# A change to a kernel

A Trainium2 kernel in Tile for eight cores. Each change is traced through the code before it is run; then its result is given, and at the end why.

## The inputs

From the reference program:

~~~python
kernel_name = 'mk_decoder_postln_d1_seqx_r8_688a04'
~~~

The reference program's inputs, by name, type and shape, before any split over the cores:

~~~text
x: bfloat16 [64, 64, 256]
ctx_2048: bfloat16 [64, 64, 256]
L0_attn_qn_g: bfloat16 [256]
L0_attn_qn_b: bfloat16 [256]
L0_attn_kvn_g: bfloat16 [256]
L0_attn_kvn_b: bfloat16 [256]
L0_attn_Wq: bfloat16 [256, 256]
L0_attn_bq: bfloat16 [256]
L0_attn_Wkv: bfloat16 [256, 512]
L0_attn_bkv: bfloat16 [512]
L0_attn_Wo: bfloat16 [256, 256]
L0_attn_bo: bfloat16 [256]
L0_attn_ln_g: bfloat16 [16]
L0_attn_ln_b: bfloat16 [16]
L0_xattn_w_in: bfloat16 [192, 64]
L0_xattn_b_in: bfloat16 [192]
L0_xattn_w_out: bfloat16 [64, 64]
L0_xattn_b_out: bfloat16 [64]
L0_xattn_w_ct: bfloat16 [64, 64]
L0_xattn_b_ct: bfloat16 [64]
L0_ffn_w_gate_up: bfloat16 [2048, 256]
L0_ffn_w_proj: bfloat16 [256, 1024]
~~~

## The kernel

This version passes the check below. Parts that the changes do not touch are left out, as marked.

~~~python
from contextlib import ExitStack
import ml_dtypes
import numpy as np
import concourse.bass as bass
import concourse.tile as tile
from concourse import mybir
ACT = mybir.ActivationFunctionType
ALU = mybir.AluOpType
AX = mybir.AxisListType
BF = mybir.dt.bfloat16
F32 = mybir.dt.float32
N_CORES = 8
def input_shard_spec():
    mesh = ("core_a", "core_b", "hbm")
    return {
        "x": (mesh, None, None),
        "ctx_2048": (mesh, None, None),
        "L0_ffn_w_gate_up": (mesh, None),
        "L0_ffn_w_proj": (None, mesh),
    }
def _consts():
    f = np.arange(128)
# ... lines 23 to 30 left out
    same = (f[:, None] // 16 == f[None, :] // 16).astype(np.float64)
# ... lines 32 to 52 left out
    on = np.ones((128, 64))
# ... lines 54 to 82 left out
    bf = np.concatenate(mats, axis=1).astype(ml_dtypes.bfloat16)
    return f32, bf, cg, cols
def kernel(tc, ins, outs):
    nc = tc.nc
# ... lines 87 to 90 left out
    cg_d = nc.inline_tensor(cg_np, name="cguard")
    with (
        tc.sbuf_pool(name="cst", bufs=1) as cp,
        tc.sbuf_pool(name="wk", bufs=2) as wk,
        tc.sbuf_pool(name="sm", bufs=4) as sm,
        tc.psum_pool(name="ps", bufs=2) as psS,
        tc.psum_pool(name="pg", bufs=1) as psG,
        tc.psum_pool(name="po", bufs=1) as psO,
        tc.psum_pool(name="pm", bufs=2) as psM,
        nc.allow_low_precision(reason="bf16 operands with fp32 accumulation"),
    ):
        def S():
            return psS.tile([128, 1024], F32, name="S", tag="S")
        def G():
            return psG.tile([128, 512], F32, name="G", tag="G")
        def O():
            return psO.tile([128, 512], F32, name="O", tag="O")
        def M(shape, dt=F32):
            return psM.tile(shape, dt, name="M", tag="M")
        onesf = cp.tile([128, 256], BF, name="ones")
        nc.vector.memset(onesf[:], 1.0)
        brow = cp.tile([128, 640], BF, name="brow")
        nc.vector.memset(brow[:].bitcast(F32), 0.0)
        r_bo = cp.tile([128, 256], BF, name="r_bo")
        nc.vector.memset(r_bo[:].bitcast(F32), 0.0)
        ones = onesf
        onec = cp.tile([128, 1], BF, name="onec")
        nc.vector.memset(onec[:], 1.0)
        epsc = cp.tile([128, 1], F32, name="epsc")
        nc.vector.memset(epsc[:], 1e-5)
        nhalf = cp.tile([128, 4], F32, name="nhalf")
        nc.vector.memset(nhalf[:], -0.5)
        dma = nc.sync.dma_start
        one = lambda ap: ap.rearrange("(o n) -> o n", o=1)
        xt = cp.tile([128, 4, 256], BF, name="xt")
        xv = ins["x"].rearrange("(t b) s d -> (b s) t d", b=2)
        dma(out=xt[:, 0:2, :], in_=xv[:, 0:2, :])
        cb = cp.tile([128, cb_np.shape[1]], BF, name="cb")
        c1 = cols["ident"][1]
        c2 = cols["sel"][0]
        dma(out=cb[:, 0:c1], in_=cb_d[:, 0:c1])
        vec = cp.tile([14, 128], BF, name="vec")
        nc.scalar.preload_act_table_set("natural_log_exp_and_others")
        for i, nm in enumerate(["qn_g", "qn_b", "kvn_g", "kvn_b"]):
            eng = nc.scalar if i < 2 else nc.sync
            eng.dma_start(out=vec[2 * i:2 * i + 2, :], in_=ins["L0_attn_" + nm].rearrange("(c p) -> c p", c=2))
        nc.gpsimd.dma_start(out=vec[8:10, :], in_=ins["L0_attn_bq"].rearrange("(c p) -> c p", c=2))
        nc.gpsimd.dma_start(out=vec[10:14, :], in_=ins["L0_attn_bkv"].rearrange("(c p) -> c p", c=4))
        wkv = cp.tile([128, 2, 512], BF, name="wkv")
        dma(out=wkv[:], in_=ins["L0_attn_Wkv"].rearrange("(c p) n -> p c n", c=2))
        wq = cp.tile([128, 2, 256], BF, name="wq")
        dma(out=wq[:], in_=ins["L0_attn_Wq"].rearrange("(c p) n -> p c n", c=2))
        dma(out=cb[:, c1:c2], in_=cb_d[:, c1:c2])
        gb16 = cp.tile([16, 2], BF, name="gb16")
        nc.gpsimd.dma_start(out=gb16[:, 0:1], in_=ins["L0_attn_ln_g"].rearrange("(n o) -> n o", o=1))
        nc.gpsimd.dma_start(out=gb16[:, 1:2], in_=ins["L0_attn_ln_b"].rearrange("(n o) -> n o", o=1))
        cf = cp.tile([128, cf_np.shape[1]], F32, name="cf")
        dma(out=cf[:], in_=cf_d[:, :])
        dma(out=cb[:, c2:], in_=cb_d[:, c2:])
        dma(out=xt[:, 2:4, :], in_=xv[:, 2:4, :])
        bdn = cp.tile([64, 5, 64], BF, name="bdn")
# ... lines 152 to 158 left out
        wo = cp.tile([128, 2, 256], BF, name="wo")
        dma(out=wo[:], in_=ins["L0_attn_Wo"].rearrange("(c p) n -> p c n", c=2))
        wsh = cp.tile([128, 768], BF, name="wsh")
# ... lines 162 to 165 left out
        enc = cp.tile([128, 4, 256], BF, name="enc")
        dma(out=enc[:], in_=ins["ctx_2048"].rearrange("(t b) s d -> (b s) t d", b=2))
        C = lambda nm: cb[:, cols[nm][0]:cols[nm][1]]
# ... lines 169 to 182 left out
        r_bout = cp.tile([128, 128], BF, name="r_bout")
        nc.vector.memset(r_bout[:].bitcast(F32), 0.0)
        bx = cp.tile([128, 5, 2, 64], BF, name="bx")
        binq, bink, binv, bout, bctr = (bx[:, i].rearrange("p u f -> p (u f)") for i in range(5))
        def ln_stats(src_list, tag):
            n = len(src_list)
            st = sm.tile([128, n, 6], F32, name="st" + tag, tag="st" + tag)
            mv = sm.tile([128, n, 2], F32, name="mv" + tag, tag="mv" + tag)
            for i, s in enumerate(src_list):
                nc.vector.bn_stats(out=st[:, i, :], in_=s)
            for i, s in enumerate(src_list):
                nc.vector.bn_aggr(out=mv[:, i, :], in_=st[:, i, :])
            return mv
        def rstd_pool(var, n, eps, tag):
            ve = sm.tile([128, n], F32, name="ve" + tag, tag="ve" + tag)
            nc.gpsimd.tensor_scalar(out=ve[:], in0=var, scalar1=eps, scalar2=1.0, op0=ALU.add, op1=ALU.mult)
            rs = sm.tile([128, n], F32, name="rs" + tag, tag="rs" + tag)
            nc.gpsimd.tensor_tensor(out=rs[:], in0=ve[:], in1=nhalf[:, 0:n], op=ALU.pow)
            return rs
        def rstd_act(var, n, tag):
            ve = sm.tile([128, n], F32, name="ve" + tag, tag="ve" + tag)
            nc.scalar.activation(out=ve[:], in_=var, func=ACT.Ln, bias=epsc[:, 0:1])
            rs = sm.tile([128, n], F32, name="rs" + tag, tag="rs" + tag)
            nc.scalar.activation(out=rs[:], in_=ve[:], func=ACT.Exp, scale=-0.5)
            return rs
        def ln_apply(dst, src, tag, act=False):
            mv = ln_stats([src], tag)
            rs = rstd_act(mv[:, :, 1], 1, tag) if act else rstd_pool(mv[:, :, 1], 1, 1e-5, tag)
            return nc.vector.tensor_scalar(out=dst, in0=src, scalar1=mv[:, 0, 0:1], scalar2=rs[:, 0:1],
                                           op0=ALU.subtract, op1=ALU.mult)
        vself, vx = [], []
        for i in range(2):
            v = cp.tile([128, 2, 16, 32], BF, name=f"vself{i}")
            vself.append(v)
            v = cp.tile([128, 4, 16, 32], BF, name=f"vx{i}")
            vx.append(v)
        for v in (vself[0], vself[1], vx[0], vx[1]):
            nc.gpsimd.memset(v[:].bitcast(F32), 0.0)
        xn = cp.tile([128, 4, 256], BF, name="xn")
        x1 = cp.tile([128, 4, 256], BF, name="x1")
        x2 = cp.tile([128, 4, 256], BF, name="x2")
        vecT = cp.tile([128, 14], F32, name="vecT")
        vecb = cp.tile([128, 14], BF, name="vecb")
        gpar = cp.tile([128, 2, 2], F32, name="gpar")
        bdt = cp.tile([128, 5, 128], BF, name="bdt")
        nc.gpsimd.memset(bdt[:].bitcast(F32), 0.0)
        wqs = cp.tile([128, 2, 256], BF, name="wqs")
        wkvs = cp.tile([128, 2, 512], BF, name="wkvs")
        marks = {}
        wrm = psO.tile([128, 512], F32, name="O", tag="O")
        def warm(rhs, n):
            w = int(rhs.shape[-1])
            for _ in range(n):
                nc.tensor.matmul(wrm[:, 0:w], lhsT=onesf[:, 0:128], rhs=rhs, start=True, stop=True)
        def setup_vec():
            pv = M([128, 14], BF)
            nc.tensor.transpose(pv[:], vec[:], ident[0:14, 0:14])
            nc.vector.tensor_copy(out=vecT[:], in_=pv[:])
            nc.vector.tensor_copy(out=vecb[:], in_=pv[:])
            for c in range(2):
                nc.vector.tensor_scalar(out=wkvs[:, c, :], in0=wkv[:, c, :], scalar1=vecT[:, 4 + c:5 + c], scalar2=None,
                                        op0=ALU.mult)
            for c in range(2):
                nc.vector.tensor_scalar(out=wqs[:, c, :], in0=wq[:, c, :], scalar1=vecT[:, c:c + 1], scalar2=None,
                                        op0=ALU.mult)
        bcol = cp.tile([128, 6], BF, name="bcol")
        def setup_bias():
            pr = M([128, 6])
            nc.tensor.matmul(pr[:], lhsT=ident, rhs=vecb[:, 8:14], start=True, stop=False, skip_group_check=True)
            for j in (2, 3, 4, 5, 0, 1):
                w, v, fs = (wq, 2, 128 * j) if j < 2 else (wkv, 6, 128 * j - 256)
                for c in range(2):
                    nc.tensor.matmul(pr[:, j:j + 1], lhsT=w[:, c, fs:fs + 128], rhs=vecb[:, v + c:v + c + 1], start=False,
                                     stop=(j == 1 and c == 1), skip_group_check=True)
            nc.vector.tensor_copy(out=bcol[:], in_=pr[:])
        def setup_bo():
            pr = M([128, 256])
            for c in range(2):
                nc.tensor.matmul(pr[0:1, :], lhsT=bcol[:, 4 + c:5 + c], rhs=wo[:, c, :], start=(c == 0), stop=False)
            nc.tensor.matmul(pr[0:1, :], lhsT=onec[:], rhs=brow[:, 384:640], start=False, stop=True)
            nc.scalar.copy(out=r_bo[0:1, :], in_=pr[0:1, :])
        def setup_gb():
            pg = M([128, 2])
            nc.tensor.matmul(pg[:], lhsT=rep[0:16, :], rhs=gb16[:], start=True, stop=True)
            gbv = cp.tile([128, 2], F32, name="gbv")
            nc.vector.tensor_copy(out=gbv[:], in_=pg[:])
            g2b = cp.tile([128, 2], F32, name="g2b")
            nc.vector.tensor_scalar(out=g2b[:], in0=gbv[:], scalar1=gbv[:, 0:1], scalar2=None, op0=ALU.mult)
            for p in range(2):
                nc.vector.tensor_scalar(out=gpar[:, p, :], in0=g2b[:], scalar1=parm[:, p:p + 1], scalar2=None, op0=ALU.mult)
        state = {}
        chk = cp.tile([128, 8], F32, name="chk")
        cgt = cp.tile([128, 1152], BF, name="cgt")
        def check(c, z, rz):
            junk = wk.tile([128, 256], BF, name="junk")
            nc.vector.scalar_tensor_tensor(out=junk[:], in0=z, scalar=1.0, in1=rz, op0=ALU.mult, op1=ALU.mult,
                                           accum_out=chk[:, c:c + 1])
        wall = cp.tile([128, 8, 768], BF, name="wall")
        def weights():
            w3 = wsh[:].rearrange("p (g e) -> p g e", e=64)
            gs = cp.tile([128, 12], F32, name="gs")
# ... lines 284 to 286 left out
            gsb = cp.tile([128, 12], BF, name="gsb")
            nc.vector.tensor_scalar(out=gsb[:], in0=gs[:], scalar1=1.0 / 64.0, scalar2=None, op0=ALU.mult)
            nc.vector.tensor_scalar(out=gsb[:], in0=gsb[:], scalar1=1e-8, scalar2=None, op0=ALU.max)
            gt = cp.tile([128, 2, 12], F32, name="gt")
# ... lines 291 to 293 left out
            qa = cp.tile([128, 12, 64], BF, name="qa")
            qb = cp.tile([128, 12, 64], BF, name="qb")
            state["w"] = (w3, gt, gsb, qa, qb)
        def weights_q(e):
            w3, gt, gsb, qa, qb = state["w"]
            if True:
                g_ = slice(4 * e, 4 * e + 4)
                bc4 = lambda ap: ap[:, g_].rearrange("p (g o) -> p g o", o=1).broadcast_to([128, 4, 64])
                nc.vector.tensor_tensor(out=qa[:, g_], in0=w3[:, g_], in1=bc4(gt[:, 0, :]), op=ALU.is_gt)
                nc.vector.tensor_tensor(out=qb[:, g_], in0=w3[:, g_], in1=bc4(gt[:, 1, :]), op=ALU.is_lt)
                nc.gpsimd.tensor_tensor(out=qa[:, g_], in0=qa[:, g_], in1=qb[:, g_], op=ALU.subtract)
                nc.gpsimd.tensor_tensor(out=qa[:, g_], in0=qa[:, g_], in1=bc4(gsb[:]), op=ALU.mult)
            state["qf"] = qa[:].rearrange("p g e -> p (g e)")
        def weights_send():
# ... lines 308 to 315 left out
            wmine = cp.tile([128, 768], BF, name="wmine")
            nc.scalar.copy(out=wmine[:], in_=pw[:])
            with tc.collective(replica_groups=[list(range(8))], shared_outs=[wall[:]], sems=1) as cc:
                (recv,) = cc.sems
                cc.remote_dma_broadcast_einops(wall[:], wmine[:], remote_sem=recv, repeat="R p f -> S p R f")
                cc.wait_inc(recv, 16, acquire=[wall[:]])
        def setup_x():
            pb = M([128, 5, 64])
            for j in range(5):
                for u in range(2):
                    if j < 4:
                        nc.tensor.matmul(pb[64 * u:64 * u + 64, j, :], lhsT=bdn[:, j, :], rhs=ident[0:64, 0:64],
                                         start=True, stop=True)
                    else:
                        nc.tensor.matmul(pb[64 * u:64 * u + 64, j, :], lhsT=ident[0:64, 0:64], rhs=bdn[:, j, :],
                                         start=True, stop=True)
# ... lines 332 to 334 left out
            for u in range(2):
                nc.gpsimd.tensor_copy(out=bx[:, :, u, :], in_=brow[:, 0:320].rearrange("p (j f) -> p j f", j=5))
        def setup_bout():
            pv_ = M([128, 1])
            nc.tensor.matmul(pv_[:], lhsT=binv, rhs=onec[:], start=True, stop=True)
            bvc = cp.tile([128, 1], BF, name="bvc")
            nc.vector.tensor_copy(out=bvc[:], in_=pv_[:])
            pb2 = M([128, 128])
            nc.tensor.matmul(pb2[0:1, :], lhsT=bvc[:], rhs=bdt[:, 3, :], start=True, stop=False)
            nc.tensor.matmul(pb2[0:1, :], lhsT=onec[:], rhs=bout, start=False, stop=True)
            nc.vector.tensor_copy(out=r_bout[0:1, :], in_=pb2[0:1, :])
        def softmax_rows(sc, n, w, mul, neg, scale):
            v = lambda tl: tl[:].rearrange("p (h k) -> p h k", k=w)
            b = lambda st: st[:].rearrange("p (h o) -> p h o", o=1).broadcast_to([128, n, w])
            s_ = wk.tile([128, 1024], F32, name="gs_", bufs=1)
            mx = sm.tile([128, n], F32, name=f"gm{n}")
            pb = wk.tile([128, 1024], BF, name="gp_", bufs=1)
# ... lines 352 to 354 left out
            nc.vector.tensor_reduce(out=mx[:], in_=v(s_), axis=AX.X, op=ALU.max)
            nc.vector.tensor_tensor(out=v(s_), in0=v(s_), in1=b(mx), op=ALU.subtract)
            nc.scalar.activation(out=s_[:], in_=s_[:], func=ACT.Exp, scale=scale)
            nc.vector.tensor_reduce(out=mx[:], in_=v(s_), axis=AX.X, op=ALU.add)
            nc.vector.reciprocal(out=mx[:], in_=mx[:])
            nc.vector.tensor_tensor(out=v(pb), in0=v(s_), in1=b(mx), op=ALU.mult)
            return pb
        def self_scores_safe(P, qk, qm):
            cq = lambda o: cgt[:, o:o + 64].rearrange("p (o k) -> p o k", o=1).broadcast_to([128, 8, 64])
            def part(rp):
# ... lines 365 to 374 left out
                both = wk.tile([128, 512], F32, name="gboth")
                nc.vector.tensor_copy(out=both[:].rearrange("p (r n) -> p r n", r=2),
                                      in_=sc[:].rearrange("p (r n) -> p r n", r=2)[:, :, 0:256])
                return (lambda tl: tl[:, 512 * rp:512 * rp + 512].rearrange("p (h k) -> p h k", k=64),
                        both[:].rearrange("p (h k) -> p h k", k=64))
            pb = softmax_rows([part(0), part(1)], 16, 64, cq(0), cq(576), 0.25)
# ... lines 381 to 387 left out
        def x_score_safe(t, k):
# ... lines 389 to 407 left out
            P = wk.tile([128, 2, 320], BF, name="Px", tag="Px", bufs=10)
            nc.vector.tensor_copy(out=P[:], in_=st[:].rearrange("p (g n) -> p g n", g=2)[:, :, 0:320])
            Ps[k] = P
        def self_gen(t, safe=False):
            def bank():
                if t > 0 or safe:
                    return G()[:]
                return S()[:, 0:512]
            mv = ln_stats([xt[:, t, :]], "0")
            rs = rstd_act(mv[:, :, 1], 1, "0") if t < 2 else rstd_pool(mv[:, :, 1], 1, 1e-5, "0")
            nc.vector.tensor_scalar(out=xn[:, t, :], in0=xt[:, t, :], scalar1=mv[:, 0, 0:1],
                                    scalar2=rs[:, 0:1], op0=ALU.subtract, op1=ALU.mult)
            yield
            pt = M([128, 2, 128], BF)
            for c in range(2):
                nc.tensor.transpose(pt[:, c, :], xn[:, t, c * 128:(c + 1) * 128], ident)
            xT = wk.tile([128, 2, 128], BF, name="xT")
            (nc.scalar.copy if t < 2 else nc.vector.tensor_copy)(out=xT[:], in_=pt[:])
            msq = sm.tile([128, 1], F32, name="msq")
            nc.vector.scalar_tensor_tensor(out=msq[:], in0=mv[:, :, 0], scalar=mv[:, 0, 0:1], in1=mv[:, :, 1], op0=ALU.mult,
                                           op1=ALU.add)
            nc.vector.tensor_scalar(out=msq[:], in0=msq[:], scalar1=1e-24, scalar2=6.4e6, op0=ALU.max, op1=ALU.mult)
            erc = sm.tile([128, 1], BF, name="erc")
# ... lines 431 to 434 left out
            for j in (2, 3, 0, 1):
                w, fs = (wqs, 128 * j) if j < 2 else (wkvs, 128 * j - 256)
                for c in range(2):
                    nc.tensor.matmul(p4[:, j, :], lhsT=w[:, c, fs:fs + 128], rhs=xT[:, c, :], start=(j == 2 and c == 0),
                                     stop=False, skip_group_check=True)
            nc.tensor.matmul(p4, lhsT=ident, rhs=bcol[:, 0:4].rearrange("p (j o) -> p j o", o=1).broadcast_to([128, 4, 128]),
                             start=False, stop=True, skip_group_check=True)
            qb_ = wk.tile([128, 512], BF, name="qb_")
            nc.scalar.copy(out=qb_[:], in_=p)
            rc = wk.tile([128, 512], BF, name="rc")
            rsn = wk.tile([128, 512], BF, name="rsn")
# ... lines 446 to 454 left out
            for u in range(2):
                ps_ = slice(64 * u, 64 * u + 64)
                dst = vs[ps_, u].rearrange("p h c -> p (h c)").rearrange("p (n c) -> p n c", c=64)
                f = dst[:, :, 0:16]
                dst = bass.AP(f.tensor, f.offset, [list(f.ap[0]), [64, 8], [48, 2], [1, 16]])
                nc.scalar.copy(out=dst, in_=pvv[ps_].rearrange("p (n a d) -> p n a d", a=2, d=16))
            yield
            cps = bank()
            nc.tensor.matmul(cps, lhsT=mT, rhs=rc[:], start=True, stop=False)
            nc.tensor.matmul(cps, lhsT=mswT, rhs=rsn[:], start=False, stop=True)
            csb = wk.tile([128, 4, 128], BF, name="csb")
            csq = wk.tile([128, 4, 128], BF, name="csq")
# ... lines 467 to 474 left out
            lnv = sm.tile([128, 128], F32, name="lnv")
            nc.scalar.activation(out=lnv[:], in_=pvar[:], func=ACT.Ln)
            rst = sm.tile([128, 128], BF, name="rst")
            nc.scalar.activation(out=rst[:], in_=lnv[:], func=ACT.Exp, scale=-0.5)
            yield
            qk = wk.tile([128, 4, 128], BF, name="qk")
            qm = wk.tile([128, 2, 2, 128], BF, name="qm")
# ... lines 482 to 490 left out
            P = wk.tile([128, 4, 256], BF, name="P")
            if safe:
                self_scores_safe(P, qk, qm)
            for rp in range(0 if safe else 2):
                sc = S()
                for r in range(2):
# ... lines 497 to 499 left out
                for j in range(2):
                    for r in range(2):
                        rr = slice(64 * rp + 32 * r, 64 * rp + 32 * r + 32)
                        for b in range(2):
                            ts = slice(64 * b, 64 * b + 64)
                            nc.tensor.matmul(sc[64 * b:64 * b + 64, 512 * r + 128 * j:512 * r + 128 * j + 128],
                                             lhsT=qk[rr, 2 + j, ts], rhs=qm[rr, j, :, ts], start=False, stop=True,
                                             skip_group_check=True)
                pp = P[:, 2 * rp:2 * rp + 2, :]
                marks[t, "mask"] = nc.scalar.activation(out=pp, in_=sc[:].rearrange("p (r n) -> p r n", r=2)[:, :, 0:256], func=ACT.Exp, scale=0.25)
            yield
            P6 = P[:].rearrange("p r (j a q) -> p r j a q", j=2, a=2)
# ... lines 512 to 514 left out
            for b in range(2):
                for a in range(2):
                    for r in range(4):
                        nc.tensor.matmul(z4[32 * r:32 * r + 32, :, b, :], lhsT=osel[:, b, a, :],
                                         rhs=P6[:, r, :, a, :], start=(a == 0 and b == 0),
                                         stop=False, skip_group_check=True)
            for j in range(2):
                for b in range(2):
                    for a in range(2):
                        for r in range(4):
                            nc.tensor.matmul(o4[32 * r:32 * r + 32, j, b, :], lhsT=vs[:, b, 8 * j + 2 * r + a, :],
                                             rhs=P6[:, r, j, a, :], start=False, stop=(a == 1 and j == 1 and b == 1),
                                             skip_group_check=True)
            lnz = wk.tile([128, 256], F32, name="lnz")
            nc.scalar.activation(out=lnz[:], in_=zo[:, 256:512], func=ACT.Ln)
            rz = wk.tile([128, 256], F32, name="rz")
            nc.scalar.activation(out=rz[:], in_=lnz[:], func=ACT.Exp, scale=-1.0)
            aT = wk.tile([128, 2, 128], BF, name="aT")
            nc.vector.tensor_tensor(out=aT[:].rearrange("p j n -> p (j n)"), in0=zo[:, 0:256], in1=rz[:], op=ALU.mult)
            if not safe:
                check(t, zo[:, 256:512], rz[:])
            yield
            po = M([128, 256])
            nc.tensor.matmul(po[:], lhsT=ident, rhs=xt[:, t, :], start=True, stop=False)
            nc.tensor.matmul(po[:], lhsT=ones[:, 0:128], rhs=r_bo[:], start=False, stop=False)
            for c in range(2):
                nc.tensor.matmul(po[:], lhsT=aT[:, c, :], rhs=wo[:, c, :], start=False, stop=(c == 1))
            marks[t] = ln_apply(x1[:, t, :], po[:], "1", act=True)
            yield
        def x_prep(t):
            xx = x1[:, t, :]
            pqk = M([128, 2, 256])
            for j, b in enumerate((binq, bink)):
                nc.tensor.matmul(pqk[:, j, :], lhsT=bdt[:, j, :], rhs=xx, start=True, stop=False)
                nc.tensor.matmul(pqk[:, j, :], lhsT=b, rhs=ones[:], start=False, stop=True)
            qks = wk.tile([128, 2, 256], BF, name="qks")
            nc.scalar.copy(out=qks[:], in_=pqk[:])
            qm = wk.tile([128, 4, 256], BF, name="xqm")
            for i in range(4):
                if i < 3 or t == 0:
                    nc.vector.tensor_scalar(out=qm[:, i, :], in0=qks[:, 0, :], scalar1=quadm[:, i:i + 1], scalar2=None,
                                            op0=ALU.mult)
                else:
                    nc.gpsimd.tensor_scalar(out=qm[:, i, :], in0=qks[:, 0, :], scalar1=quadm[:, i:i + 1], scalar2=1.0,
                                            op0=ALU.mult, op1=ALU.mult)
            pvv = M([128, 2, 128])
            for c in range(2):
                nc.tensor.matmul(pvv[:, c, :], lhsT=xx[:, 128 * c:128 * c + 128], rhs=bdt[:, 2, :], start=True, stop=True)
            vs = vx[t % 2]
            fl = vs[:].rearrange("p c h k -> p (c h k)").rearrange("p (g k) -> p g k", k=128)
            src = pvv[:].rearrange("p c (g i d) -> p (c g) i d", i=4, d=8)
            def put(p0, p1, g0, s0, n):
                f = fl[p0:p1, g0:g0 + n]
                dst = bass.AP(f.tensor, f.offset, [list(f.ap[0]), [128, n], [40, 4], [1, 8]])
                nc.scalar.copy(out=dst, in_=src[p0:p1, s0:s0 + n])
            put(0, 128, 0, 0, 8)
            put(0, 64, 8, 4, 4)
            put(64, 128, 12, 0, 4)
            state[t] = (qks, qm, vs, [None] * 8)
        def x_score(t, k):
            qks, qm, vs, Ps = state[t]
            i, n = k // 2, k % 2
            sc = S()
            pe = k in (0, 4)
            if pe:
                for qd in range(2):
                    nc.tensor.matmul(sc[:, 512 * qd:512 * qd + 320], lhsT=ident, rhs=bandb, start=True, stop=False,
                                     skip_group_check=True)
            kw = dict(start=not pe, stop=True, skip_group_check=True)
            for qd in range(2):
                rr = slice(64 * n + 32 * qd, 64 * n + 32 * qd + 32)
                b = 512 * qd
                kb = lambda k_: qks[rr, 1, 64 * k_:64 * k_ + 64]
                nc.tensor.matmul(sc[0:64, b + 128:b + 320], lhsT=kb(2), rhs=qm[rr, i, 64:256], **kw)
                nc.tensor.matmul(sc[64:128, b:b + 192], lhsT=kb(1), rhs=qm[rr, i, 0:192], **kw)
                nc.tensor.matmul(sc[0:64, b:b + 128], lhsT=kb(0), rhs=qm[rr, i, 0:128], **kw)
                nc.tensor.matmul(sc[64:128, b + 192:b + 320], lhsT=kb(3), rhs=qm[rr, i, 128:256], **kw)
            P = wk.tile([128, 2, 320], BF, name="Px", tag="Px", bufs=10)
            state[t, "mask"] = nc.scalar.activation(out=P[:], in_=sc[:].rearrange("p (g n) -> p g n", g=2)[:, :, 0:320],
                                                    func=ACT.Exp, scale=8.0 ** -0.5)
            Ps[k] = P
            if pe:
                return
            pv4 = P[:].rearrange("p g (s q) -> p g s q", q=64)
            eng = nc.gpsimd if t > 0 and k in (1, 3, 5) else nc.vector
            eng.tensor_tensor(out=pv4, in0=pv4,
                                    in1=band.rearrange("p (o s) q -> p o s q", o=1).broadcast_to([128, 2, 5, 64]),
                                    op=ALU.mult)
        AVSEQ = [(0, 0, 128, 0, 0, 128), (1, 192, 320, 0, 128, 256), (2, 128, 192, 1, 64, 128), (3, 128, 192, 2, 128, 192)]
        def x_av(t, i):
            qks, qm, vs, Ps = state[t]
            if i == 0:
                state[t, "o"] = O()
            o = state[t, "o"]
            for den in range(2):
                base = 256 * den
                for s, (va, a, b, vo, qa, qb) in enumerate(AVSEQ):
                    for n in range(2):
                        for qd in range(2):
                            g = 2 * n + qd
                            P = Ps[2 * i + n]
                            lhsT = oxat[:, vo, i, :] if den else vs[:, va, 8 * n + 4 * qd + i, :]
                            nc.tensor.matmul(o[32 * g:32 * g + 32, base + qa:base + qb], lhsT=lhsT, rhs=P[:, qd, a:b],
                                             start=(s == 0 and i == 0 and den == 0), stop=(s == 3 and i == 3),
                                             skip_group_check=True)
        def x_post_a(t, safe=False):
            o = state[t, "o"]
            rz = wk.tile([128, 256], F32, name="rzx")
            lnz = wk.tile([128, 256], F32, name="lnzx")
            nc.scalar.activation(out=lnz[:], in_=o[:, 256:512], func=ACT.Ln)
            state[t, "rz"] = nc.scalar.activation(out=rz[:], in_=lnz[:], func=ACT.Exp, scale=-1.0)
            oT = wk.tile([128, 256], BF, name="oT")
            nc.vector.tensor_tensor(out=oT[:], in0=o[:, 0:256], in1=rz[:], op=ALU.mult)
            state[t, "oT"] = oT
            if not safe:
                check(4 + t, o[:, 256:512], rz[:])
        def x_post_b(t):
            pw_ = M([128, 256])
            nc.tensor.matmul(pw_[:], lhsT=r_bout[:], rhs=ones[:], start=True, stop=False)
            nc.tensor.matmul(pw_[:], lhsT=bdt[:, 3, :], rhs=state[t, "oT"][:], start=False, stop=True)
            y = wk.tile([128, 256], BF, name="y")
            nc.vector.scalar_tensor_tensor(out=y[:], in0=pw_[:], scalar=0.0, in1=enc[:, t, :], op0=ALU.max, op1=ALU.mult)
            state[t, "y"] = y
        def x_post_c(t):
            pc = M([128, 256])
            nc.tensor.matmul(pc[:], lhsT=ident, rhs=x1[:, t, :], start=True, stop=False)
            nc.tensor.matmul(pc[:], lhsT=bctr, rhs=ones[:], start=False, stop=False)
            nc.tensor.matmul(pc[:], lhsT=bdt[:, 4, :], rhs=state[t, "y"][:], start=False, stop=True)
            ln_apply(x2[:, t, :], pc[:], "2", act=(t < 3))
        ov = out.rearrange("b s d -> (b s) d").rearrange("(r t p) d -> t p r d", r=8, t=4)
        EPS = float(np.finfo(np.float32).eps)
        hh, hs, fin, every, x2T = [], [], [], [], {}
        for t in range(4):
            hh.append(cp.tile([128, 8, 128], BF, name=f"hh{t}"))
            hs.append(cp.tile([128, 8, 128], BF, name=f"hs{t}"))
            w = 256 if t < 3 else 258
            fin.append(cp.tile([128, w], BF, name=f"fin{t}"))
            every.append(cp.tile([128, 8, w], BF, name=f"every{t}"))
        def ffn_in(t):
            pt2 = M([128, 2, 128], BF)
            for c in range(2):
                nc.tensor.transpose(pt2[:, c, :], x2[:, t, 128 * c:128 * c + 128], ident)
            x2T[t] = wk.tile([128, 2, 128], BF, name="x2T")
            nc.vector.tensor_copy(out=x2T[t][:], in_=pt2[:])
        def gu_mm(dst, t, base, g):
            for k in range(4):
                ht = 4 * g + k
                for c in range(2):
                    off = c * 256 + (ht % 2) * 128
                    nc.tensor.matmul(dst[:, 128 * k:128 * k + 128], lhsT=wall[:, base + ht // 2, off:off + 128],
                                     rhs=x2T[t][:, c, :], start=(c == 0), stop=(c == 1))
        def halves(t, g):
            return (hh[t][:, 4 * g:4 * g + 4, :].rearrange("p k n -> p (k n)"),
                    hs[t][:, 4 * g:4 * g + 4, :].rearrange("p k n -> p (k n)"))
        def ffn_early(t, g):
            hv, hq = halves(t, g)
            pg_ = G()
            gu_mm(pg_[:], t, 0, g)
            pu_ = M([128, 512])
            gu_mm(pu_[:], t, 4, g)
            ee = wk.tile([128, 512], BF, name="ee")
            nc.scalar.activation(out=ee[:], in_=pg_[:], func=ACT.Exp, scale=-1.0)
            gu = wk.tile([128, 512], BF, name="gu")
            nc.vector.tensor_copy(out=gu[:], in_=pu_[:])
            nc.vector.tensor_tensor(out=gu[:], in0=gu[:], in1=pg_[:], op=ALU.mult)
            nc.vector.tensor_scalar(out=ee[:], in0=ee[:], scalar1=1e18, scalar2=None, op0=ALU.min)
            ln = wk.tile([128, 512], F32, name="lns")
            nc.scalar.activation(out=ln[:], in_=ee[:], func=ACT.Ln, bias=1.0)
            nc.scalar.activation(out=ee[:], in_=ln[:], func=ACT.Exp, scale=-1.0)
            nc.vector.tensor_tensor(out=hv, in0=gu[:], in1=ee[:], op=ALU.mult)
            nc.gpsimd.tensor_tensor(out=hq, in0=hv, in1=hv, op=ALU.mult)
        def ffn_late(t, g):
            hv, hq = halves(t, g)
            pgu = S()
            gu_mm(pgu[:, 0:512], t, 0, g)
            gu_mm(pgu[:, 512:1024], t, 4, g)
            sg = wk.tile([128, 512], BF, name="sg", bufs=4)
            nc.scalar.activation(out=sg[:], in_=pgu[:, 0:512], func=ACT.Silu)
            nc.vector.tensor_tensor(out=hv, in0=sg[:], in1=pgu[:, 512:1024], op=ALU.mult)
            if (t, g) == (3, 1):
                nc.vector.tensor_tensor(out=hq, in0=hv, in1=hv, op=ALU.mult)
            else:
                nc.scalar.activation(out=hq, in_=hv, func=ACT.Square)
        def ffn_out(t):
            ps_ = M([128, 1])
            for ht in range(8):
                nc.tensor.matmul(ps_[:], lhsT=hs[t][:, ht, :], rhs=onec[:], start=(ht == 0), stop=(ht == 7))
            ms = sm.tile([128, 1], F32, name="ms")
            nc.vector.tensor_scalar(out=ms[:], in0=ps_[:], scalar1=1.0 / 1024.0, scalar2=EPS, op0=ALU.mult, op1=ALU.add)
            inv = sm.tile([128, 1], F32, name="inv")
            nc.gpsimd.tensor_tensor(out=inv[:], in0=ms[:], in1=nhalf[:, 0:1], op=ALU.pow)
            pp = G()
            for ht in range(8):
                nc.tensor.matmul(pp[:, 0:256], lhsT=hh[t][:, ht, :], rhs=wall[:, ht, 512:768], start=(ht == 0),
                                 stop=(ht == 7))
            yy = wk.tile([128, 256], F32, name="yy")
            nc.vector.scalar_tensor_tensor(out=yy[:], in0=pp[:, 0:256], scalar=inv[:, 0:1], in1=x2[:, t, :],
                                           op0=ALU.mult, op1=ALU.add)
            ln_apply(fin[t][:, 0:256], yy[:], "3")
        def ffn_send(t, cc, sem):
            cc.remote_dma_broadcast_einops(every[t][:], fin[t][:], remote_sem=sem, repeat="R p f -> S p R f")
            cc.wait_inc(sem, 16, acquire=[every[t][:]])
            for q in range(2):
                ps = slice(64 * q, 64 * q + 64)
                nc.sync.dma_start(out=ov[t][ps], in_=every[t][ps, :, 0:256])
        def step(g):
            try:
                next(g)
                return True
            except StopIteration:
                return False
        sg_ = [self_gen(t) for t in range(4)]
        with tc.manual_schedule(engines={mybir.EngineType.PE}):
            step(sg_[0])
            warm(onesf[:], 18)
            setup_vec()
            step(sg_[0])
            setup_bias()
            warm(onesf[:], 2)
            step(sg_[1])
            step(sg_[0])
            setup_gb()
            step(sg_[1])
            warm(onesf[:], 3)
            step(sg_[0])
            step(sg_[1])
            step(sg_[0])
            setup_x()
            warm(onesf[:], 2)
            step(sg_[0])
            step(sg_[1])
            warm(onesf[:], 4)
            step(sg_[0])
            with tc.issue_after(marks[0, "mask"].ins):
                weights()
            setup_bo()
            step(sg_[1])
            step(sg_[0])
            step(sg_[1])
            step(sg_[2])
            setup_bout()
            warm(onesf[:], 2)
            step(sg_[0])
            step(sg_[2])
            warm(onesf[:], 6)
            x_prep(0)
            def sa(t):
                if t < 4:
                    step(sg_[t])
            opened = ExitStack()
            def warm_m(n):
                wm = M([128, 512])
                for _ in range(n):
                    nc.tensor.matmul(wm[:], lhsT=ident, rhs=cb[:, 0:512], start=True, stop=True)
            def cc_send(t):
                if t == 0:
                    state["cc"] = opened.enter_context(tc.collective(
                        replica_groups=[list(range(8))], shared_outs=[e[:] for e in every], sems=4))
                ffn_send(t, state["cc"], state["cc"].sems[t])
            FFN = {(2, 0): ("in", 0), (2, 2): ("e", 0, 0), (2, 3): ("e", 0, 1), (3, 0): ("in", 1), (3, 1): ("e", 1, 0),
                   (3, 2): ("e", 1, 1), (3, 3): ("out", 0)}
            def ffn_step(t, i):
                what, *a = FFN.get((t, i), ("",))
                if what == "in":
                    ffn_in(*a)
                elif what == "e":
                    ffn_early(*a)
                elif what == "out":
                    ffn_out(*a)
                    cc_send(*a)
            AHEAD = ("2", "", "", "2p")
            BEHIND = ("1", "b12", "c2", "332")
            def run(t, i, todo):
                for what in todo:
                    if what in "123":
                        sa(t + int(what))
                    elif what == "p" and t < 3:
                        x_prep(t + 1)
                    elif what == "b" and t > 0:
                        x_post_b(t - 1)
                    elif what == "c" and t > 0:
                        x_post_c(t - 1)
            for t in range(4):
                for i in range(4):
                    x_score(t, 2 * i)
                    x_score(t, 2 * i + 1)
                    run(t, i, AHEAD[i] if t + i > 0 else "12")
                    if i > 0:
                        x_av(t, i - 1)
                    elif t > 0:
                        x_av(t - 1, 3)
                        with tc.high_priority():
                            x_post_a(t - 1)
                    run(t, i, BEHIND[i])
                    ffn_step(t, i)
                    if t == 0 and i > 0:
                        with tc.issue_after(state[t, "mask"].ins):
                            weights_q(i - 1)
                    if t == 1 and i == 1:
                        weights_send()
            x_av(3, 3)
            ffn_in(2)
            with tc.high_priority():
                x_post_a(3)
            warm_m(2)
            with tc.high_priority():
                x_post_b(3)
            ffn_late(2, 0)
            with tc.high_priority():
                x_post_c(3)
            ffn_late(2, 1)
        with tc.manual_schedule(engines={mybir.EngineType.PE, mybir.EngineType.Pool}):
            ffn_out(1)
            cc_send(1)
            dev = sm.tile([128, 8], F32, name="dev")
            nc.vector.tensor_scalar(out=dev[:], in0=chk[:], scalar1=-256.0, scalar2=None, op0=ALU.add)
            nc.vector.tensor_tensor(out=dev[:], in0=dev[:], in1=dev[:], op=ALU.mult)
            nc.vector.tensor_scalar(out=dev[:], in0=dev[:], scalar1=1.0 / 16.0, scalar2=None, op0=ALU.is_lt)
            okr = sm.tile([128, 1], F32, name="okr")
            nc.vector.tensor_reduce(out=okr[:], in_=dev[:], axis=AX.X, op=ALU.min)
            nc.vector.tensor_copy(out=fin[3][:, 256:258], in_=okr[:].broadcast_to([128, 2]))
            ffn_in(3)
            ffn_late(3, 0)
            ffn_late(3, 1)
            ffn_out(2)
            cc_send(2)
            ffn_out(3)
            cc_send(3)
            opened.close()
            okm = sm.tile([128, 1], BF, name="okm")
            nc.vector.tensor_reduce(out=okm[:], in_=every[3][:, :, 256], axis=AX.X, op=ALU.min)
            pf = M([1, 1])
            nc.tensor.matmul(pf[:], lhsT=okm[:], rhs=onec[:], start=True, stop=True)
            fi = sm.tile([1, 1], mybir.dt.int32, name="fi")
            nc.vector.tensor_scalar(out=fi[:], in0=pf[:], scalar1=127.5, scalar2=None, op0=ALU.is_lt)
            rv = nc.values_load(fi[0:1, 0:1], min_val=0, max_val=1)
            with tc.If(rv > 0):
                nc.sync.dma_start(out=cgt[:], in_=cg_d[:, :])
                for t in range(4):
                    for _ in self_gen(t, safe=True):
                        pass
                    x_prep(t)
                    for k in range(8):
                        x_score_safe(t, k)
                    for i in range(4):
                        x_av(t, i)
                    x_post_a(t, safe=True)
                    x_post_b(t)
                    x_post_c(t)
                    ffn_in(t)
                    ffn_late(t, 0)
                    ffn_late(t, 1)
                    ffn_out(t)
                with tc.collective(replica_groups=[list(range(8))], shared_outs=[e[:] for e in every], sems=4) as cc:
                    for t in range(4):
                        ffn_send(t, cc, cc.sems[t])
~~~

## The check

Each version is built for the chip and then run in the instruction-level simulator with its race detector on. The run must end, and the outputs must be finite and agree with the reference within bounds. A version can fail by a data race, a semaphore race, a deadlock, NaN or inf, wrong values, a read of memory that it has not written, or a refusal by the build. The simulator fills memory that was never written with NaN and refuses most reads of bytes that still belong to an earlier tile. Tile gives a tile its slot at its first write; tiles of one tag take their slots in the order in which the code first writes them, while other ready work may be reordered; a deadlock over slots is found when the kernel is built.

## Change 1, to the kernel above

~~~diff
--- before.py
+++ after.py
@@ -635,11 +635,14 @@
             y = wk.tile([128, 256], BF, name="y")
             nc.vector.scalar_tensor_tensor(out=y[:], in0=pw_[:], scalar=0.0, in1=enc[:, t, :], op0=ALU.max, op1=ALU.mult)
             state[t, "y"] = y
-        def x_post_c(t):
+        def x_post_c(t, split=False):
             pc = M([128, 256])
             nc.tensor.matmul(pc[:], lhsT=ident, rhs=x1[:, t, :], start=True, stop=False)
             nc.tensor.matmul(pc[:], lhsT=bctr, rhs=ones[:], start=False, stop=False)
             nc.tensor.matmul(pc[:], lhsT=bdt[:, 4, :], rhs=state[t, "y"][:], start=False, stop=True)
+            if split:
+                mv = ln_stats([pc[:]], "2")
+                return pc[:], mv, rstd_pool(mv[:, :, 1], 1, 1e-5, "2")
             ln_apply(x2[:, t, :], pc[:], "2", act=(t < 3))
         ov = out.rearrange("b s d -> (b s) d").rearrange("(r t p) d -> t p r d", r=8, t=4)
         EPS = float(np.finfo(np.float32).eps)
@@ -683,34 +686,50 @@
             nc.scalar.activation(out=ee[:], in_=ln[:], func=ACT.Exp, scale=-1.0)
             nc.vector.tensor_tensor(out=hv, in0=gu[:], in1=ee[:], op=ALU.mult)
             nc.gpsimd.tensor_tensor(out=hq, in0=hv, in1=hv, op=ALU.mult)
-        def ffn_late(t, g):
-            hv, hq = halves(t, g)
+        gup, sgs, pps, invs, lns = {}, {}, {}, {}, {}
+        def late_mm(t, g):
             pgu = S()
             gu_mm(pgu[:, 0:512], t, 0, g)
             gu_mm(pgu[:, 512:1024], t, 4, g)
             sg = wk.tile([128, 512], BF, name="sg", bufs=4)
             nc.scalar.activation(out=sg[:], in_=pgu[:, 0:512], func=ACT.Silu)
-            nc.vector.tensor_tensor(out=hv, in0=sg[:], in1=pgu[:, 512:1024], op=ALU.mult)
+            gup[t, g], sgs[t, g] = pgu, sg
+        def late_h(t, g):
+            hv, hq = halves(t, g)
+            nc.vector.tensor_tensor(out=hv, in0=sgs[t, g][:], in1=gup[t, g][:, 512:1024], op=ALU.mult)
             if (t, g) == (3, 1):
                 nc.vector.tensor_tensor(out=hq, in0=hv, in1=hv, op=ALU.mult)
             else:
                 nc.scalar.activation(out=hq, in_=hv, func=ACT.Square)
-        def ffn_out(t):
+        def out_sq(t):
             ps_ = M([128, 1])
             for ht in range(8):
                 nc.tensor.matmul(ps_[:], lhsT=hs[t][:, ht, :], rhs=onec[:], start=(ht == 0), stop=(ht == 7))
             ms = sm.tile([128, 1], F32, name="ms")
             nc.vector.tensor_scalar(out=ms[:], in0=ps_[:], scalar1=1.0 / 1024.0, scalar2=EPS, op0=ALU.mult, op1=ALU.add)
-            inv = sm.tile([128, 1], F32, name="inv")
-            nc.gpsimd.tensor_tensor(out=inv[:], in0=ms[:], in1=nhalf[:, 0:1], op=ALU.pow)
-            pp = G()
+            invs[t] = sm.tile([128, 1], F32, name="inv")
+            nc.gpsimd.tensor_tensor(out=invs[t][:], in0=ms[:], in1=nhalf[:, 0:1], op=ALU.pow)
+        def out_mm(t):
+            pp = G() if t % 2 else O()
             for ht in range(8):
                 nc.tensor.matmul(pp[:, 0:256], lhsT=hh[t][:, ht, :], rhs=wall[:, ht, 512:768], start=(ht == 0),
                                  stop=(ht == 7))
+            pps[t] = pp
+        def out_y(t):
             yy = wk.tile([128, 256], F32, name="yy")
-            nc.vector.scalar_tensor_tensor(out=yy[:], in0=pp[:, 0:256], scalar=inv[:, 0:1], in1=x2[:, t, :],
+            nc.vector.scalar_tensor_tensor(out=yy[:], in0=pps[t][:, 0:256], scalar=invs[t][:, 0:1], in1=x2[:, t, :],
                                            op0=ALU.mult, op1=ALU.add)
-            ln_apply(fin[t][:, 0:256], yy[:], "3")
+            mv = ln_stats([yy[:]], "3")
+            lns[t] = (yy[:], mv, rstd_pool(mv[:, :, 1], 1, 1e-5, "3"))
+        def ln_finish(dst, t):
+            src, mv, rs = lns[t]
+            nc.vector.tensor_scalar(out=dst, in0=src, scalar1=mv[:, 0, 0:1], scalar2=rs[:, 0:1],
+                                    op0=ALU.subtract, op1=ALU.mult)
+        def ffn_out(t):
+            out_sq(t)
+            out_mm(t)
+            out_y(t)
+            ln_finish(fin[t][:, 0:256], t)
         def ffn_send(t, cc, sem):
             cc.remote_dma_broadcast_einops(every[t][:], fin[t][:], remote_sem=sem, repeat="R p f -> S p R f")
             cc.wait_inc(sem, 16, acquire=[every[t][:]])
@@ -782,8 +801,8 @@
                 elif what == "out":
                     ffn_out(*a)
                     cc_send(*a)
-            AHEAD = ("2", "", "", "2p")
-            BEHIND = ("1", "b12", "c2", "332")
+            AHEAD = ("", "", "", "2p")
+            BEHIND = ("21", "b12", "c2", "332")
             def run(t, i, todo):
                 for what in todo:
                     if what in "123":
@@ -798,14 +817,16 @@
                 for i in range(4):
                     x_score(t, 2 * i)
                     x_score(t, 2 * i + 1)
-                    run(t, i, AHEAD[i] if t + i > 0 else "12")
-                    if i > 0:
+                    run(t, i, AHEAD[i] if t + i > 0 else "1")
+                    if i > 1:
                         x_av(t, i - 1)
-                    elif t > 0:
+                    elif i == 0 and t > 0:
                         x_av(t - 1, 3)
                         with tc.high_priority():
                             x_post_a(t - 1)
                     run(t, i, BEHIND[i])
+                    if i == 1:
+                        x_av(t, 0)
                     ffn_step(t, i)
                     if t == 0 and i > 0:
                         with tc.issue_after(state[t, "mask"].ins):
@@ -819,13 +840,19 @@
             warm_m(2)
             with tc.high_priority():
                 x_post_b(3)
-            ffn_late(2, 0)
-            with tc.high_priority():
-                x_post_c(3)
-            ffn_late(2, 1)
-        with tc.manual_schedule(engines={mybir.EngineType.PE, mybir.EngineType.Pool}):
-            ffn_out(1)
-            cc_send(1)
+            late_mm(2, 0)
+        with tc.manual_schedule(engines={mybir.EngineType.PE, mybir.EngineType.Pool, mybir.EngineType.DVE}):
+            lns["x"] = x_post_c(3, split=True)
+            late_mm(2, 1)
+            late_h(2, 0)
+            ln_finish(x2[:, 3, :], "x")
+            out_sq(1)
+            ffn_in(3)
+            late_h(2, 1)
+            late_mm(3, 0)
+            late_mm(3, 1)
+            out_mm(1)
+            out_y(1)
             dev = sm.tile([128, 8], F32, name="dev")
             nc.vector.tensor_scalar(out=dev[:], in0=chk[:], scalar1=-256.0, scalar2=None, op0=ALU.add)
             nc.vector.tensor_tensor(out=dev[:], in0=dev[:], in1=dev[:], op=ALU.mult)
@@ -833,12 +860,19 @@
             okr = sm.tile([128, 1], F32, name="okr")
             nc.vector.tensor_reduce(out=okr[:], in_=dev[:], axis=AX.X, op=ALU.min)
             nc.vector.tensor_copy(out=fin[3][:, 256:258], in_=okr[:].broadcast_to([128, 2]))
-            ffn_in(3)
-            ffn_late(3, 0)
-            ffn_late(3, 1)
-            ffn_out(2)
+            late_h(3, 0)
+            ln_finish(fin[1][:, 0:256], 1)
+            cc_send(1)
+            out_sq(2)
+            out_mm(2)
+            late_h(3, 1)
+            out_y(2)
+            out_sq(3)
+            out_mm(3)
+            ln_finish(fin[2][:, 0:256], 2)
+            out_y(3)
             cc_send(2)
-            ffn_out(3)
+            ln_finish(fin[3][:, 0:256], 3)
             cc_send(3)
             opened.close()
             okm = sm.tile([128, 1], BF, name="okm")
@@ -862,8 +896,9 @@
                     x_post_b(t)
                     x_post_c(t)
                     ffn_in(t)
-                    ffn_late(t, 0)
-                    ffn_late(t, 1)
+                    for g in range(2):
+                        late_mm(t, g)
+                        late_h(t, g)
                     ffn_out(t)
                 with tc.collective(replica_groups=[list(range(8))], shared_outs=[e[:] for e in every], sems=4) as cc:
                     for t in range(4):
~~~

### Trace

1. The hunks, in order.
 - `x_post_c` gains `split=False`. With it, the PSUM tile `pc` (tag M), `mv` and the Pool `rs` are returned and nothing is written to `x2`.
 - `ffn_late` becomes `late_mm` (S tile, `sg`) and `late_h` (`hh`, `hs`). `ffn_out` becomes `out_sq` (M, `ms`, `inv`), `out_mm` (G if `t` is odd, O if even), `out_y` (`yy`, stats, `rs3`) and `ln_finish`.
 - `AHEAD`/`BEHIND` strings: sa pieces move from before to after the `x_av` place at i=0.
 - Main loop: `x_av(t, 0)` moves behind `run(t, i, BEHIND[i])` at i=1, and t=0,i=0 runs "1" ahead.
 - Tail: `late_mm(2, 0)` ends block one. Block two adds DVE to the manual engines and interleaves the pieces. `ffn_out(1..3)` is unrolled and `cc_send(1)` comes later.
 - Safe path: `late_mm`/`late_h` in a loop of two.

2. PSUM pools. S is [128,1024] F32, 4096 bytes, two banks, times 2 bufs = 4 banks. G is one bank, O one, M two. The sum is 8, which is all the 2 KiB banks the Trainium skill gives per partition (PSUM page). No pool changes size, so space is not at issue. G and O each have exactly one slot: `tc.psum_pool(name="po", bufs=1)`.

3. Do the self_gen pieces still come in time? For t=0, i=0 the old order was sa(1), sa(2), then sa(1). The new order is "1" ahead and "21" behind, so sa(1), sa(2), sa(1): identical. For t=1, i=0 the old order was sa(3), `x_av(0,3)`, sa(2); the new one is `x_av(0,3)`, sa(3), sa(2). Piece counts per t are unchanged at every `x_prep`, so `x1[:, t, :]` is complete where `x_prep` reads it. Some pieces lie partly in left-out lines of self_gen, but the count needs none of them.

4. Does deferring `x_av(t, 0)` starve `Px`? At (t,1), scores 0 to 3 of t have been issued, and `x_av(t,0)` reads `Ps[0]` and `Ps[1]`. It still precedes scores 4 and 5 at (t,2). At (t,0) the live tiles are at most 6 and 7 of t-1 plus 0 and 1 of t. With `bufs=10` there is room, so this is settled.

5. The O tag in the main loop. Its first tile is `wrm`, last written by `warm(onesf[:], 6)` before `x_prep(0)`, so it is free for t=0. Then `state[t, "o"] = O()` in `x_av(t, 0)` at (t,1). `x_av(t,1)` follows at (t,2), `x_av(t,2)` at (t,3), and `x_av(t,3)` at (t+1,0), where `x_post_a(t)` reads `o[:, 256:512]` and `o[:, 0:256]`. The tile of t=0 is therefore live from (0,1) to (1,0), and the next is first written at (1,1). For t=0, 1, 2 the single slot passes on cleanly if nothing else takes O between.

6. Does anything else take O now? `out_mm` has `pp = G() if t % 2 else O()`. Its callers in the loop go through `FFN`, where `(3, 3): ("out", 0)`. `ffn_step(3, 3)` calls `ffn_out(0)`, which runs `out_sq(0)` and then `out_mm(0)`. With t=0, `0 % 2` is 0, so `pp = O()`. The earlier code took `pp = G()` here.

7. The order around (3,3) by hand.
 - (3,1): `x_av(3, 0)` writes a new O tile, `state[3, "o"]`.
 - (3,2): `x_av(3, 1)` adds to it.
 - (3,3): scores 6 and 7; AHEAD "2p" does nothing at t=3, since sa(5) fails `t < 4` and x_prep needs `t < 3`; `x_av(3, 2)`; BEHIND "332" is empty as well; then `ffn_step(3, 3)`, whose `out_mm(0)` writes a second O tile.
 - After the loop: `x_av(3, 3)` writes `state[3, "o"]` again, and `x_post_a(3)` reads it.
 The first tile cannot be released before `x_post_a(3)`, whose Ln and DVE multiply depend on the matmuls of `x_av(3, 3)`.

8. Can the scheduler place `x_av(3, 3)` ahead of `out_mm(0)`? Both are TensorE work within `with tc.manual_schedule(engines={mybir.EngineType.PE})`, so PE keeps the written order: `out_mm(0)` first. `tc.high_priority()` wraps only `x_post_a(3)` and cannot advance its producer on PE. The first matmul of `out_mm(0)` waits for the only O slot. The slot waits for `x_post_a(3)`, that waits for `x_av(3, 3)`, and that stands behind `out_mm(0)`. The cycle closes with no timing in it.

9. Could the two share the slot? They are distinct tiles of one tag with `bufs=1`, so the second takes its slot at its first write only once the first tile is finished with. `(s == 3 and i == 3)` shows group 3's last matmul is still to come. No second O slot exists, since `po` has `bufs=1`, and the eight banks are all allotted.

10. The tail, briefly, as if that point were passed. S: `late_mm(2,0)` and `late_mm(2,1)` fill both slots. `late_h(2,0)` and `late_h(2,1)` read them before `late_mm(3,0)` and `late_mm(3,1)` in both PE and DVE order, and DVE does not wait there on a later PE item. M: `pc` holds one slot until `ln_finish(x2[:, 3, :], "x")`; `out_sq(1)` uses the other, and `ffn_in(3)` needs `x2[:, 3]`, which DVE writes before its own copy in that step. No cycle.

11. G and O in the tail: `out_mm(1)` takes G, read by `out_y(1)`; `out_mm(2)` takes O, after `x_post_a(3)`; `out_mm(3)` takes G after `out_y(1)` on DVE. `yy` has two slots: the third is written in `out_y(3)`, after `ln_finish(..., 1)`. `sg` has four, one for each `late_mm`. `hs[3]` is complete after `late_h(3, 1)`, before `out_sq(3)`. `fin[3]` gets columns 256:258 from `okr` and 0:256 from `ln_finish` before `cc_send(3)`.

12. Operands: `late_h` and `out_y` each read one PSUM tensor on DVE. `rstd_pool` on Pool reads `mv` in SBUF, so no Pool access to PSUM arises. In the safe path `x_post_a(t)` precedes `ffn_out(t)`, so O is free for even t there.

13. Weighing: the tail's rearrangement holds by the printed lines. The parity choice in `out_mm` also reaches t=0 in the main loop, where the single O slot belongs to `state[3, "o"]` with a later PE write still due. That wait is circular on every schedule and would be met while slots are assigned, before any value is computed. The forecast is a deadlock over the O slot, found by the build.

Verdict before the run: it deadlocks (chance of passing: 3 in 100).

### Result

The version deadlocked.

~~~text
concourse.bass_interp.DeadlockException: Deadlock detected!
Tile O_2161 (needed by I-2162, InstMatmult from kernel.py::715) is waiting for a slot of tag 'O' (without tag= or offset=, a tile's tag is its name) of pool 'po' (bufs=1); all of that tag's slots are held by O_1931.
If the tiles on a line above must be live at the same time, raise bufs= for their tag or give some of them another tag.
Core 0, ins I-2163, InstMatmult from kernel.py::715 deadlocked waiting for instruction I-2162, InstMatmult from kernel.py::715 to start in instruction I-2163
Core 0, ins I-2164, InstMatmult from kernel.py::715 deadlocked waiting for instruction I-2163, InstMatmult from kernel.py::715 to start in instruction I-2164
Core 0, ins I-2171, InstTensorScalarPtr from kernel.py::720 deadlocked waiting for instruction I-2169, InstMatmult from kernel.py::715 to complete in instruction I-2171
Core 0, ins I-2174, InstBNStats from kernel.py::192 deadlocked waiting for instruction I-2171, InstTensorScalarPtr from kernel.py::720 to complete in instruction I-2174
Core 0, ins I-2175, InstBNStatsAggregate from kernel.py::194 deadlocked waiting for instruction I-2174, In
~~~

## Trying a fix

Steps 6 to 8 found it: O_2161, needed by I-2162 at kernel.py::715, is the tile of `out_mm(0)`, and O_1931 is `state[3, "o"]`. A repair must keep t=0 off O; only t=2 needs O, after `x_post_a(3)`. No second printed slip shows.

~~~diff
--- before.py
+++ after.py
@@ -711,5 +711,5 @@
             nc.gpsimd.tensor_tensor(out=invs[t][:], in0=ms[:], in1=nhalf[:, 0:1], op=ALU.pow)
         def out_mm(t):
-            pp = G() if t % 2 else O()
+            pp = O() if t == 2 else G()
             for ht in range(8):
                 nc.tensor.matmul(pp[:, 0:256], lhsT=hh[t][:, ht, :], rhs=wall[:, ht, 512:768], start=(ht == 0),
~~~

`out_mm(0)` returns to G, whose last tile before it belongs to `ffn_early(1, 1)` and is read without waiting for any later PE work. The tail keeps G, O, G for t=1, 2, 3, and no bank is added. In the safe path t=0 follows `self_gen(0)` on G in order. The risk left is a fault in the tail, where DVE keeps written order for the first time; its S, M and `yy` orders hold when followed by hand. Chance of passing: 88 in 100.

The patched version passed the check.

The pass confirms that moving t=0 off O removes the deadlock and that the tail behind it holds in the check; the patched version was not run on a chip. It cures the fault for the check. It gives up O for t=0 only. "only t=2 needs O" is too strong: by the printed order G would also serve t=2, after `out_y(1)`, and O keeps the change's spread. "A repair must keep t=0 off O" is too strong as well: `out_mm(0)` written behind `x_av(3, 3)` on PE could also take O, once `x_post_a(3)` has read the earlier tile.

## Why change 1 failed

The rule is the stated one on slots: with `bufs=1` a second O tile waits at its first write until the first tile has had its last use, and the manual order on PE lets no later matmul pass the waiting one. The first kernel had the same order of `ffn_step(3, 3)` and `x_av(3, 3)`. Its `ffn_out` took `G()` for every `t`, which kept it off that slot.

On a chip. The build stops while the instructions are being ordered, so no program exists and nothing reaches a chip.

The trace in hindsight. The forecast was right, by the true cause. Step 6 decided it, and steps 7 to 9 closed the cycle. Read literally, one clause of step 8 is too narrow: `tc.high_priority()` wraps not only `x_post_a(3)` but also `x_post_b(3)` and, in the loop, `x_post_a(t - 1)`. None of these moves `x_av(3, 3)` on PE, so the step's conclusion stands. Recounted: S 4 banks, G 1, O 1, M 2, total 8. In step 11 "the third" `yy` holds within the tail; with `out_y(0)` in the loop it is the fourth, and the slot still frees in time. Step 5's clean hand-over assumes that the left-out lines take no O tile in between; the patched version keeps those lines and passed. The failing run does not settle the tail of steps 10 to 12, but the patched version keeps that tail and passed with it.

To carry over. When a change moves a PSUM tile to another tag with `bufs=1`, list every call of the helper, early loop calls included, and check that in the manual PE order the last write of the slot's present tile comes before the new tile's first write, and that no reader of the present tile waits for work placed behind that first write.
